# A change to a kernel

A Trainium2 kernel in raw Bass. Each change is traced through the code before it is run; then its result is given, and at the end why.

## The inputs

From the reference program:

~~~python
kernel_name = 'mk_sandwich_d1_jaxref_r4_050e3d'
_drawn_inputs = setup_inputs
def setup_inputs(seed: int=0):
    np.random.seed(seed)
    _w = jnp.asarray
    def _L0_attn_setup():
        import jax, jax.numpy as jnp
        import numpy as np
        H = 1024
        D = H // 4
        key = jax.random.key(seed)
        k1, k2, k3, k4, k5 = jax.random.split(key, 5)
        x = jax.random.normal(k1, (4, 1024, H), dtype=jnp.float32)
        s_in = 1.0 / np.sqrt(H)
        Wqkv = jax.random.normal(k2, (H, 3 * D), dtype=jnp.float32) * s_in
        bqkv = jax.random.normal(k3, (3 * D,), dtype=jnp.float32) * 0.01
        Wo = jax.random.normal(k4, (D, H), dtype=jnp.float32) * (1.0 / np.sqrt(D))
        bo = jax.random.normal(k5, (H,), dtype=jnp.float32) * 0.01
        return {'x': x, 'Wqkv': Wqkv, 'bqkv': bqkv, 'Wo': Wo, 'bo': bo}
    _L0_attn_in = _L0_attn_setup()
    def _L0_ffn_setup():
        import jax, jax.numpy as jnp
        import numpy as np
        D = 1024
        F = 2752
        B, S = (4, 512)
        key = jax.random.key(seed)
        k_x, k_g, k_u, k_d = jax.random.split(key, 4)
        scale = 0.02
        return {'x': jax.random.normal(k_x, (B, S, D), dtype=jnp.float32), 'W_gate': jax.random.normal(k_g, (F, D), dtype=jnp.float32) * scale, 'W_up': jax.random.normal(k_u, (F, D), dtype=jnp.float32) * scale, 'W_down': jax.random.normal(k_d, (D, F), dtype=jnp.float32) * scale}
    _L0_ffn_in = _L0_ffn_setup()
    _d = {'L0_attn_x': _L0_attn_in['x'], 'L0_attn_Wqkv': _L0_attn_in['Wqkv'], 'L0_attn_bqkv': _L0_attn_in['bqkv'], 'L0_attn_Wo': _L0_attn_in['Wo'], 'L0_attn_bo': _L0_attn_in['bo'], 'L0_ffn_W_gate': _L0_ffn_in['W_gate'], 'L0_ffn_W_up': _L0_ffn_in['W_up'], 'L0_ffn_W_down': _L0_ffn_in['W_down']}
    _x0 = _d['L0_attn_x']
    _d['L0_attn_x'] = jax.random.normal(jax.random.fold_in(jax.random.key(seed), 1), (1, 2048, 1024), dtype=_x0.dtype)
    del _x0
    return _d
def setup_inputs(seed=0):
    import zlib
    import numpy as np
    out = dict(_drawn_inputs(seed))
    spreads = {}
    factors = {}
    for name, (base, spread) in spreads.items():
        noise = np.random.default_rng([zlib.crc32(name.encode()), seed]).standard_normal(out[name].shape)
        drawn = base * np.exp(spread * noise) if base else spread * noise
        out[name] = jnp.asarray(drawn.astype(out[name].dtype))
    for name, factor in factors.items():
        out[name] = (out[name] * factor).astype(out[name].dtype)
    return out
~~~

## The kernel

This version passes the check below. Parts that the changes do not touch are left out, as marked.

~~~python
import concourse.bass as bass
from concourse import mybir
F32 = mybir.dt.float32
F32R = mybir.dt.float32r
ACT = mybir.ActivationFunctionType
ALU = mybir.AluOpType
AX = mybir.AxisListType
P = 128
S = 2048
C = 1024
D = 256
F = 2752
EPS = 1e-5
BANK = 512
KC = C // P
KD = D // P
WT = 3 * KD
TILES = S // P
BLOCK = 512
TPB = BLOCK // P
BLOCKS = S // BLOCK
FULL = F // P
REST = F - FULL * P
# ... lines 24 to 29 left out
POOL_K = 3
DVE_K = KC - POOL_K
HIGH, LOW = 0, 1
KH = KC // 2
# ... lines 34 to 42 left out
LNT = TILES - TPB
# ... lines 44 to 112 left out
def transformer_block(nc, x, xt, wqkv, bqk, bv, wo, bo, wffn, out):
# ... lines 114 to 121 left out
    rows_first = at("rows_first", 0, [TPB, C])
    x_tile = at("x_tile", 16, [TPB, C])
    wqkv_raw = at("wqkv_raw", 48, [WT, KC, P])
    xt_f32 = at("xt_f32", 112, [KC, BLOCK])
    norm_rows = at("norm_rows", 128, [2, BLOCK])
    x_rows = at("x_rows", 136, [TPB, C])
# ... lines 128 to 156 left out
    res = at("res", 144, [TPB, C])
# ... lines 158 to 182 left out
    ps = nc.alloc_psum_tensor("ps", [P, 8, BANK], F32)
# ... lines 184 to 190 left out
    stats_dram = nc.dram_tensor("stats_dram", [BLOCKS, 2, BLOCK], F32)
    sem = nc.alloc_semaphore
    class Norm:
        def __init__(self, name, places):
# ... lines 195 to 198 left out
            self.rstd = tiny(name + "_rstd", [places])
            self.stats_done = sem(name + "_stats_done")
# ... lines 201 to 203 left out
    norm_x = Norm("norm_x", TPB)
    norm_a = Norm("norm_a", 1)
    norm_l = Norm("norm_l", 1)
    norm_y = Norm("norm_y", TPB)
    ident_cleared, ident_ready, scalars_set = sem("ident_cleared"), sem("ident_ready"), sem("scalars_set")
    bqkv_loaded, bo_loaded = sem("bqkv_loaded"), sem("bo_loaded")
    wqkv_loaded = [sem(f"wqkv_loaded{m}") for m in range(WT)]
    wqkv_high, wqk_low, wv_low = sem("wqkv_high"), sem("wqk_low"), sem("wv_low")
    wo_loaded, wo_high, wo_low = sem("wo_loaded"), sem("wo_high"), sem("wo_low")
    x_half_loaded = [sem(f"x_half_loaded{h}") for h in range(HALF)]
    x_loaded = [sem(f"x_loaded{i}") for i in range(1, TPB)]
# ... lines 215 to 220 stand in the diff
    v_ready, v_halved, v_summed = sem("v_ready"), sem("v_halved"), sem("v_summed")
    v_high, v_low = sem("v_high"), sem("v_low")
    q_high, q_low, s_ready = sem("q_high"), sem("q_low"), sem("s_ready")
    bank_maxed, row_maxed, max_negated = sem("bank_maxed"), sem("row_maxed"), sem("max_negated")
    exp_done, sum_done, sum_inverted = sem("exp_done"), sem("sum_done"), sem("sum_inverted")
    pt_ready, pt_high, pt_low = sem("pt_ready"), sem("pt_high"), sem("pt_low")
    pv_ready, o_halved, o_ready = sem("pv_ready"), sem("o_halved"), sem("o_ready")
    ot_ready, ot_high, ot_low = sem("ot_ready"), sem("ot_high"), sem("ot_low")
    a_ready, a_copied, a_normed = sem("a_ready"), sem("a_copied"), sem("a_normed")
    x_res_loaded, x1_ready = sem("x_res_loaded"), sem("x1_ready")
    x1_stored, x1n_done = sem("x1_stored"), sem("x1n_done")
    xq_ready, xq_evicted, xq_stored = sem("xq_ready"), sem("xq_evicted"), sem("xq_stored")
    xp_loaded, xs_done, xs_stored, t1_loaded = sem("xp_loaded"), sem("xs_done"), sem("xs_stored"), sem("t1_loaded")
    wdt_ready, wdt_stored = sem("wdt_ready"), sem("wdt_stored")
    wgt_stored = sem("wgt_stored")
# ... lines 236 to 242 stand in the diff
    t_ready, rest_t_ready = sem("t_ready"), sem("rest_t_ready")
    w_high, w_low, slot_used = sem("w_high"), sem("w_low"), sem("slot_used")
    rest_silued, rest_done, rest_cleared = sem("rest_silued"), sem("rest_done"), sem("rest_cleared")
    e1_done, u2_done, u3_done = sem("e1_done"), sem("u2_done"), sem("u3_done")
    c22_done, c11_done, c21_done, c12_done = sem("c22_done"), sem("c11_done"), sem("c21_done"), sem("c12_done")
    silu_done, h_done, s_done, hsp_stored = sem("silu_done"), sem("h_done"), sem("s_done"), sem("hsp_stored")
    d_copied, d_added, c21_copied, tile_done = sem("d_copied"), sem("d_added"), sem("c21_copied"), sem("tile_done")
    res_loaded = [sem(f"res_loaded{i}") for i in range(TPB)]
    last_res_loaded = sem("last_res_loaded")
    yn_done, y_summed, out_stored = sem("yn_done"), sem("y_summed"), sem("out_stored")
    def cols(i, width=P):
        return bass.ds(i * width, width) if type(i) is not int else slice(i * width, (i + 1) * width)
    def three(pe, dst, stat, mov, first, last, reread=False):
        pe.matmul(dst, stat(HIGH), mov(HIGH), start=first, stop=False, skip_group_check=reread)
        pe.matmul(dst, stat(HIGH), mov(LOW), start=False, stop=False, skip_group_check=reread)
        return pe.matmul(dst, stat(LOW), mov(HIGH), start=False, stop=last, skip_group_check=reread)
# ... lines 259 to 272 left out
    def piece(tile, h, part=None):
        if part is None:
# ... lines 275 to 292 left out
    def e1_of(P_, p):
        return e1_first if P_ == 0 and p == 0 else e1[p % 2]
    def bank_of(P_, p, j):
        if P_ == 0 and p == 0 and j == 1:
            return 0
        return 4 * (p % 2) + (0, 2, 1, 3, 0, 2, 3)[j]
    with nc.Block() as block:
        @block.sync
        def _(sp):
            for h in range(HALF):
# ... lines 303 to 345 stand in the diff
            block_normed(BLOCKS - 1)
            sp.dma_start(wo_raw[:], wo[:, :, :]).then_inc(wo_loaded, 16)
            sp.wait_ge(v_low, TILES)
            sp.dma_start(bo_sb[:], bo[:, :]).then_inc(bo_loaded, 16)
            def load_residual(t):
                sp.dma_start(x_res[:], x[t * P:(t + 1) * P, :]).then_inc(x_res_loaded, 16)
            def store_x1(t):
                sp.wait_ge(x1_ready, t + 1)
                sp.dma_start(x1_dram[t * P:(t + 1) * P, :], x1_of(t)).then_inc(x1_stored, 16)
            def next_residual(t):
# ... lines 356 to 378 left out
            def load_pair(p, buffer=None):
                buffer = pair_buffer(p) if buffer is None else buffer
# ... lines 381 to 469 left out
            def load_operand(n):
# ... lines 471 to 473 left out
                elif n == FIRST_DOWN[0]:
                    sp.wait_ge(w_low, pair_last(0, PAIRS - 2, range(PRODS)) + 1)
                elif n == FIRST_DOWN[0] + RING // 2:
# ... lines 477 to 480 left out
                elif key[0] == "d":
# ... lines 482 to 485 left out
                    elif kind == "q":
# ... lines 487 to 498 left out
            def load_late(i):
                sp.dma_start(res[:, 1, :], x1_dram[row_block(BLOCKS - 1, i), :]).then_inc(late_loaded, 16)
            def load_res(P_, T, i, place):
                sp.dma_start(res[:, place, :], x1_dram[row_block(2 * P_ + T, i), :]).then_inc(res_loaded[place], 16)
# ... lines 503 to 506 left out
            for p in range(PAIRS):
# ... lines 508 to 514 left out
                elif p + 1 < PAIRS:
                    store_sums(p + 1)
                i = late_tile(p, LATE_STORE)
                if i is not None:
                    for g in range(2):
                        store_xq(LNT + i, g, res[:, 1, cols(g, BLOCK)].rearrange("p (k t) -> p k t", k=KH))
                i = late_tile(p, LATE_LOAD)
                if i is not None:
                    if i == 0:
                        sp.wait_ge(x1_stored, 16 * TILES)
                    sp.wait_ge(xq_stored, 32 * (LNT + i))
# ... lines 526 to 608 left out
        def _(pool):
# ... lines 610 to 615 left out
            pool.wait_ge(scalars_set, 1)
            def rstd(norm, n, i):
                pool.wait_ge(norm.moments_done, n + 1)
                pool.tensor_tensor(norm.var_eps[:, i:i + 1], norm.moments[:, 1, i:i + 1], eps[:],
                                   ALU.add).then_inc(norm.eps_added, 1)
                pool.wait_ge(norm.eps_added, n + 1)
                pool.tensor_tensor(norm.rstd[:, i:i + 1], norm.var_eps[:, i:i + 1], minus_half[:],
                                   ALU.pow).then_inc(norm.rstd_done, 1)
            def sum_x1(t):
                pool.wait_ge(x_res_loaded, x_res_count(t))
# ... lines 626 to 640 stand in the diff
                rstd(norm_x, n, n % TPB)
            for d in range(KD):
# ... lines 643 to 653 stand in the diff
                if k > 0:
                    pool.wait_ge(wdt_stored, 16 * k)
                pool.tensor_tensor(tt[:, TT1, :], w_raw[:, raw + Q12, :], w_raw[:, raw + Q11, :],
                                   ALU.subtract).then_inc(wdt_ready, 1)
                pool.tensor_tensor(tt[:, TT3, :], w_raw[:, raw + Q22, :], w_raw[:, raw + Q12, :],
                                   ALU.subtract).then_inc(wdt_ready, 1)
                pool.wait_ge(wdt_ready, 4 * k + 1)
                pool.tensor_tensor(tt[:, TT2, :], w_raw[:, raw + Q22, :], tt[:, TT1, :],
                                   ALU.subtract).then_inc(wdt_ready, 1)
                pool.wait_ge(wdt_ready, 4 * k + 3)
# ... lines 664 to 669 left out
            def pair_sums(p, buffer=None):
                raw = 4 * (pair_buffer(p) if buffer is None else buffer)
                n = sum_rank(p)
                if buffer is None:
# ... lines 674 to 713 left out
            def attend(t):
# ... lines 715 to 717 left out
                if 3 <= t < TILES - 1:
                    rstd(norm_l, t - 3, 0)
# ... lines 720 to 728 left out
                rstd(norm_a, t - 2, 0)
# ... lines 730 to 767 left out
            def sum_y(P_, T, i):
                n = 8 * P_ + 4 * T + i
                pool.wait_ge(yn_done, n + 1)
                if P_ == 1 and T == 1:
                    pool.wait_ge(last_res_loaded, 16)
                    rows = last_res[:, i, :]
                else:
# ... lines 775 to 781 left out
                    rows = res[:, place, :]
                y = y_all[:, 2 * T:2 * T + 2, i, :]
                pool.tensor_tensor(y, y, rows.rearrange("p (h n) -> p h n", h=HALF), ALU.add).then_inc(y_summed, 1)
            def rstd_y(P_, T, i):
                rstd(norm_y, 8 * P_ + 4 * T + i, i)
# ... lines 787 to 793 left out
            for t in (TILES - 2, TILES - 1):
                rstd(norm_a, t, 0)
                sum_x1(t)
            for p in range(PAIRS):
# ... lines 798 to 801 left out
                if late_tile(p, LATE_STATS) is not None:
                    rstd(norm_l, LNT + late_tile(p, LATE_STATS), 0)
# ... lines 804 to 818 left out
                rstd_y(1, 1, i)
        @block.scalar
        def _(act):
            def split_wqkv(m):
                act.wait_ge(wqkv_loaded[m], 16)
                if m < 2 * KD:
                    dst = wqk[:, HIGH, :, cols(m)]
                else:
                    dst = wv[:, :, HIGH, cols(m - 2 * KD)]
                act.copy(dst, wqkv_raw[:, m, :, :]).then_inc(wqkv_high, 1)
            def xt_group(n, i, g):
# ... lines 830 to 835 stand in the diff
                else:
                    act.wait_ge(v_ready, n + 1)
                act.copy(xn_t[:, HIGH, 4 * g:4 * g + 4, cols(i)],
                         xt_f32[:, 4 * g:4 * g + 4, cols(i)]).then_inc(xt_high, 1)
            def qk_out(b):
                for m in range(2 * KD):
                    act.wait_ge(qk_ready, b * (2 * KD) + (m + 1))
                    d = m % KD
                    if m < KD:
                        act.activation(q_t[:, d, cols(b, BLOCK)], ps[:, m, :], ACT.Identity,
                                       bias=bqk_sb[:, m:m + 1]).then_inc(q_copied, 1)
                    else:
                        act.activation(k_t[:, d, HIGH, cols(b, BLOCK)], ps[:, m, :], ACT.Identity,
                                       bias=bqk_sb[:, m:m + 1]).then_inc(k_high, 1)
            def v_out(n, i):
                act.wait_ge(v_summed, n + 1)
                act.copy(v[:, n, HIGH, :], v_sum[:, i % 2, :]).then_inc(v_high, 1)
            for i in range(TPB):
                xt_group(i, i, 0)
                xt_group(i, i, 1)
                if i == 0:
                    split_wqkv(0)
# ... lines 858 to 871 stand in the diff
            act.wait_ge(wo_loaded, 16)
            act.wait_ge(xt_low, 2 * TILES)
            act.copy(wo_sb[:, HIGH, :, :], wo_raw[:]).then_inc(wo_high, 1)
            qk_out(BLOCKS - 1)
            def q_split(t):
                if type(t) is not int or t > 0:
                    act.wait_ge(s_ready, t * 4)
                else:
                    act.wait_ge(q_copied, KD * BLOCKS)
                act.copy(q_tile[:, HIGH, :, :], q_t[:, :, cols(t)]).then_inc(q_high, 1)
            def ot_split(t):
                act.wait_ge(ot_ready, t + 1)
                act.copy(o_t[:, HIGH, :, :], ps[:, 7, 0:D].rearrange("p (k t) -> p k t", k=KD)).then_inc(ot_high, 1)
            def pt_split(t, g, bank):
                act.wait_ge(pt_ready, t * 4 + (g + 1))
                act.copy(probs_t[:, HIGH, 4 * g:4 * g + 4, :],
                         ps[:, bank, :].rearrange("p (k t) -> p k t", k=4)).then_inc(pt_high, 1)
            def exponentials(t):
                act.wait_ge(max_negated, t + 1)
                for g in range(4):
                    act.activation(probs[:, cols(g, BANK)], ps[:, g, :], ACT.Exp, bias=neg_max[:],
                                   scale=float(D) ** -0.5, accum_out=bank_sum[:, g:g + 1]).then_inc(exp_done, 1)
            def o_out(t):
                act.wait_ge(sum_inverted, t + 1)
                act.wait_ge(pv_ready, t + 1)
                act.activation(o_half[:], ps[:, 6, D:2 * D], ACT.Copy, scale=inv_sum[:]).then_inc(o_halved, 1)
            def evict_xq(u, g):
                act.wait_ge(xq_ready, 2 * u + g + 1)
                if u < LNT:
# ... lines 901 to 904 left out
                    dst = xt_tile[u % 2][:, KH * g:KH * g + KH, :]
                    bank = 7
                else:
                    dst = res[:, 1, cols(g, BLOCK)].rearrange("p (k t) -> p k t", k=KH)
                    bank = late_bank(g)
                act.copy(dst, ps[:, bank, :].rearrange("p (k t) -> p k t", k=KH)).then_inc(xq_evicted, 1)
            def high(n):
# ... lines 912 to 920 left out
                elif key[0] == "r":
# ... lines 922 to 925 left out
                else:
# ... lines 927 to 929 left out
                    elif p == 1:
# ... lines 931 to 933 left out
                act.copy(operand(n, HIGH), source(n)).then_inc(w_high, 1)
# ... lines 935 to 944 left out
            def split_high_half(P_, slot, h):
                if P_ == 1 and slot in (S1, S2, S3, S4):
                    act.wait_ge((s1_done, s2_done, s3_done, s4_done)[(S1, S2, S3, S4).index(slot)], h + 1)
                elif h == 0:
# ... lines 949 to 951 left out
                act.copy(piece(xc[slot], h, HIGH), piece(xc_raw[slot], h)).then_inc(xc_high, 1)
            def attend(t):
# ... lines 954 to 962 left out
                if t == TILES - 1:
                    act.wait_ge(xs_stored, 64 * TPB)
                    act.wait_ge(xq_stored, 32 * (LNT - 1))
# ... lines 966 to 972 left out
            first = (BLOCKS - 1) * TPB
# ... lines 974 to 995 left out
            def copy_m1(P_, p):
                gp = P_ * PAIRS + p
                act.wait_ge(slot_used, used(P_, (p, 0)))
                if gp == 0:
                    act.wait_ge(xq_stored, 32 * LNT)
# ... lines 1001 to 1004 left out
                act.copy(e1_of(P_, p)[:], ps[:, 4 * (p % 2), :]).then_inc(e1_done, 1)
# ... lines 1006 to 1015 left out
            def gates(P_):
                for key in gate_order(P_):
# ... lines 1018 to 1044 left out
                    if P_ == 0 and j == 5:
                        for g, stage in enumerate((LATE_NORM, LATE_MORE)):
                            if late_tile(p, stage) is not None:
                                evict_xq(LNT + late_tile(p, stage), g)
            def copy_out(P_, i, k):
# ... lines 1050 to 1054 left out
                dst = (YC11, YC22, YC12)[i - 1]
                act.copy(y_all[:, dst, k, :], ps[:, (4, 0, 4)[i - 1] + k, :]).then_inc(d_copied, 1)
# ... lines 1057 to 1073 left out
            for i in range(TPB):
                act.wait_ge(slot_used, used_step(0, STEPS - 1))
                act.copy(y_all[:, YC21, i, :], ps[:, 4 + i, :]).then_inc(c21_copied, 1)
# ... lines 1077 to 1079 left out
        def _(dve):
            def row_stats(norm, i, src):
                for h in range(HALF):
                    dve.bn_stats(norm.stats[:, i, h, :], src[:, cols(h, BANK)]).then_inc(norm.stats_done, 1)
            def stats_in(norm, n):
                dve.wait_ge(norm.stats_done, n * 2 + 2)
            def moments(norm, i):
                dve.bn_aggr(norm.moments[:, :, i], norm.stats[:, i, :, :]).then_inc(norm.moments_done, 1)
            def normed(norm, n, i, src, done):
                dve.wait_ge(norm.rstd_done, n + 1)
                dve.tensor_scalar(src, src, norm.moments[:, 0, i:i + 1], norm.rstd[:, i:i + 1],
                                  ALU.subtract, ALU.mult).then_inc(done, 1)
            def low(dst, src, high):
                return dve.tensor_tensor(dst, src, high.bitcast(F32), ALU.subtract)
            def x_stats(i):
                dve.wait_ge(x_loaded[i - 1], 16)
                row_stats(norm_x, i, x_tile[:, i, :])
            def x_normed(n, i):
                normed(norm_x, n, i, x_tile[:, i, :], xn_done)
            def split_wqk(m):
                dve.wait_ge(wqkv_high, m + 1)
                low(wqk[:, LOW, :, cols(m)], wqkv_raw[:, m, :, :], wqk[:, HIGH, :, cols(m)]).then_inc(wqk_low, 1)
            def xt_group(n, i, g):
                dve.wait_ge(xt_high, n * 2 + (g + 1))
                k = slice(4 * g, 4 * g + 4)
                low(xn_t[:, LOW, k, cols(i)], ps[:, 4 + 2 * (i % 2) + g, :].rearrange("p (k t) -> p k t", k=4),
                    xn_t[:, HIGH, k, cols(i)]).then_inc(xt_low, 1)
            def centre(b, k):
# ... lines 1108 to 1114 stand in the diff
                dve.wait_ge(xt_high, n * 2 + (g + 1))
                k = slice(4 * g, 4 * g + 4)
                low(xn_t[:, LOW, k, cols(i)], xt_f32[:, k, cols(i)], xn_t[:, HIGH, k, cols(i)]).then_inc(xt_low, 1)
            def k_split(b):
                for d in range(KD):
                    dve.wait_ge(k_high, b * KD + (d + 1))
                    m = KD + d
                    dve.scalar_tensor_tensor(out=k_t[:, d, LOW, cols(b, BLOCK)], in0=ps[:, m, :],
                                             scalar=bqk_sb[:, m:m + 1],
                                             in1=k_t[:, d, HIGH, cols(b, BLOCK)].bitcast(F32),
                                             op0=ALU.add, op1=ALU.subtract).then_inc(k_low, 1)
            def v_add(n, i):
                dve.wait_ge(v_ready, n + 1)
                bank = ps[:, 4 + i, :]
                dve.tensor_tensor(v_half[:], bank[:, D:2 * D], bv_sb[:], ALU.add).then_inc(v_halved, 1)
                dve.wait_ge(v_halved, n + 1)
                dve.tensor_tensor(v_sum[:, i % 2, :], bank[:, 0:D], v_half[:], ALU.add).then_inc(v_summed, 1)
# ... lines 1132 to 1154 stand in the diff
                k_split(b)
                for i in range(TPB):
                    v_add(b * TPB + i, i)
                    v_split(b * TPB + i, i)
            for h in range(HALF):
                dve.wait_ge(x_half_loaded[h], 16)
                dve.bn_stats(norm_x.stats[:, 0, h, :], x_tile[:, 0, cols(h, BANK)]).then_inc(norm_x.stats_done, 1)
            stats_in(norm_x, 0)
            moments(norm_x, 0)
            def x_moments(i):
                x_stats(i)
                stats_in(norm_x, i)
                moments(norm_x, i)
            def both_groups(i):
                xt_group(i, i, 0)
                xt_group(i, i, 1)
            x_moments(1)
            x_normed(0, 0)
            x_moments(2)
            x_normed(1, 1)
            both_groups(0)
            x_normed(2, 2)
            split_wqk(0)
            both_groups(1)
            x_moments(3)
            both_groups(2)
# ... lines 1181 to 1198 stand in the diff
            def q_split(t):
                dve.wait_ge(q_high, t + 1)
                low(q_tile[:, LOW, :, :], q_t[:, :, cols(t)], q_tile[:, HIGH, :, :]).then_inc(q_low, 1)
            def invert_sum(t):
                dve.wait_ge(exp_done, t * 4 + 4)
                dve.reduce_sum(row_sum[:], bank_sum[:], AX.X).then_inc(sum_done, 1)
                dve.wait_ge(sum_done, t + 1)
                dve.reciprocal(inv_sum[:], row_sum[:]).then_inc(sum_inverted, 1)
            def ot_split(t):
                dve.wait_ge(ot_high, t + 1)
# ... lines 1209 to 1224 left out
            def a_out(t, h):
                if t >= TILES - 2:
                    dve.wait_ge(xq_ready, 2 * (LNT - 2 + t - (TILES - 2)) + 2)
# ... lines 1228 to 1240 left out
            def a_norm(t):
                normed(norm_a, t, 0, x1_of(t), a_normed)
# ... lines 1243 to 1279 left out
            def x1_norm(t, g):
                u = t - 3
                if g == 1:
                    dve.wait_ge(x1_ready, u + 1)
                    row_stats(norm_l, 0, x1_tile)
                if g == 2:
                    stats_in(norm_l, u)
                    moments(norm_l, 0)
                if g == 3:
                    if u > 1:
                        dve.wait_ge(xq_ready, 2 * (u - 1))
                    dve.wait_ge(norm_l.rstd_done, u + 1)
                    dve.tensor_scalar(x1n[:, u % 2, :], x1_tile[:], norm_l.moments[:, 0, 0:1], norm_l.rstd[:, 0:1],
                                      ALU.subtract, ALU.mult).then_inc(x1n_done, 1)
            def attend(t):
# ... lines 1295 to 1304 left out
                if t >= 2:
                    dve.wait_ge(x_res_loaded, t * 16 - 16)
                    if 3 <= t < last:
                        dve.wait_ge(x1n_done, t - 2)
# ... lines 1309 to 1318 left out
            first = (BLOCKS - 1) * TPB
# ... lines 1320 to 1344 left out
            def rest_mult(P_, b):
                dve.wait_ge(rest_silued, 2 * P_ + b + 1)
                rows = slice(REST, P)
                dve.tensor_tensor(h_rest[rows, b, :], h_rest[rows, b, :], ps[rows, 2 + b, :],
                                  ALU.mult).then_inc(rest_done, 1)
            def sum_c21(P_, p, other):
                gp = P_ * PAIRS + p
                dst = hs[:, HA21, :] if is_up(p) else gs[:, YC21, :]
                dve.tensor_tensor(dst, ps[:, 4 * (p % 2) + 2, :], other[:], ALU.add).then_inc(c21_done, 1)
                if is_up(p):
                    dve.wait_ge(c21_done, gp + 1)
                    dve.wait_ge(silu_done, silu_count(P_, p - 1, 3))
                    dve.tensor_tensor(dst, dst, gs[:, YC21, :], ALU.mult).then_inc(h_done, 1)
            def post(P_, p, j):
# ... lines 1359 to 1369 left out
                if j == 3:
# ... lines 1371 to 1379 left out
                    dst = hs[:, HA22, :] if is_up(p) else gs[:, YC22, :]
                    dve.tensor_tensor(dst, bank, u3[:], ALU.add).then_inc(c22_done, 1)
                    if is_up(p):
                        dve.wait_ge(c22_done, gp + 1)
                        dve.wait_ge(silu_done, silu_count(P_, p - 1, 2))
                        dve.tensor_tensor(dst, dst, gs[:, YC22, :], ALU.mult).then_inc(h_done, 1)
# ... lines 1386 to 1391 left out
                if j == 6:
                    dve.wait_ge(slot_used, used(P_, (p, 6)))
                    dst = hs[:, HA12, :] if is_up(p) else gs[:, YC12, :]
                    dve.tensor_tensor(dst, bank, u2[:], ALU.add).then_inc(c12_done, 1)
                    if is_up(p):
                        dve.wait_ge(c12_done, gp + 1)
                        dve.wait_ge(silu_done, silu_count(P_, p - 1, 4))
                        dve.tensor_tensor(dst, dst, gs[:, YC12, :], ALU.mult).then_inc(h_done, 1)
# ... lines 1400 to 1404 left out
                dve.tensor_tensor(hs[:, HA11, :], gs[:, YC11, :], gs[:, YC12, :], ALU.mult).then_inc(h_done, 1)
                dve.wait_ge(silu_done, silu_count(P_, MIXED, 2))
                dve.tensor_tensor(hs[:, HA21, :], gs[:, YC21, :], gs[:, YC22, :], ALU.mult).then_inc(h_done, 1)
            def late_norm(p, j):
                i = late_tile(p, LATE_STATS)
                if i is not None and j == 0:
                    dve.wait_ge(late_loaded, 16 * i + 16)
                    row_stats(norm_l, 0, res[:, 1, :])
                if i is not None and j == 1:
                    stats_in(norm_l, LNT + i)
# ... lines 1415 to 1421 stand in the diff
                    a_out(last, 1)
                if j == 1:
                    a_stats(last - 1)
                    a_moments(last - 1)
                if j == 3:
                    a_norm(last - 1)
                    a_stats(last)
                if j == 6:
                    a_moments(last)
                    a_norm(last)
# ... lines 1432 to 1460 left out
            def d_add(P_, i, k):
                dve.wait_ge(slot_used, used_step(P_, i * KP - 1))
                dst = y_all[:, (YC12, YC22, YC11)[i - 4], k, :]
                dve.wait_ge(d_copied, 12 * P_ + (8, 4, 0)[i - 4] + k + 1)
                dve.tensor_tensor(dst, ps[:, (0, 4, 0)[i - 4] + k, :], dst, ALU.add).then_inc(d_added, 1)
            def y_stats(P_, T, i):
# ... lines 1467 to 1473 left out
                for h in range(HALF):
                    dve.bn_stats(norm_y.stats[:, i, h, :], sources[h]).then_inc(norm_y.stats_done, 1)
# ... lines 1476 to 1478 left out
            def y_norm(P_, T, i):
                dve.wait_ge(norm_y.rstd_done, 8 * P_ + 4 * T + i + 1)
                y = y_all[:, 2 * T:2 * T + 2, i, :]
                dve.tensor_scalar(y, y, norm_y.moments[:, 0, i:i + 1], norm_y.rstd[:, i:i + 1],
# ... lines 1483 to 1521 left out
            def last_stats(i, h):
# ... lines 1523 to 1528 left out
                dve.bn_stats(norm_y.stats[:, i, h, :], src).then_inc(norm_y.stats_done, 1)
            def last_norm(i, h, done=None):
                src = y_all[:, YC22, i, :] if h else ps[:, 4 + i, :]
                op = dve.tensor_scalar(y_all[:, YC21 + h, i, :], src, norm_y.moments[:, 0, i:i + 1],
                                       norm_y.rstd[:, i:i + 1], ALU.subtract, ALU.mult)
                if done is not None:
# ... lines 1535 to 1537 left out
            for i in range(TPB):
                last_stats(i, 0)
                dve.wait_ge(norm_y.stats_done, 2 * (8 + TPB) + TPB + i + 1)
# ... lines 1541 to 1550 left out
                    for h in range(HALF):
                        dve.wait_ge(yn_done, 8 + TPB + i + 1 + h)
                        y = y_all[:, YC21 + h, i, :]
                        dve.tensor_tensor(y, y, last_res[:, i, cols(h, BANK)], ALU.add).then_inc(y_summed, 1)
        @block.tensor
        def _(pe):
            pe.wait_ge(ident_ready, 1)
            def transposes(bank, k0, src, count):
                for j in range(count):
                    last = pe.transpose(ps[:, bank, cols(j)], src[:, cols(k0 + j)], ident[:])
                return last
# ... lines 1562 to 1570 stand in the diff
                pe.wait_ge(wqk_low, m + 1)
                for k in range(KC):
                    last = three(pe, ps[:, m, :], lambda p: wqk[:, p, k, cols(m)], lambda p: xn_t[:, p, k, :],
                                 k == 0, k == KC - 1)
                last.then_inc(qk_ready, 1)
            def qk(b):
                for k in range(KC):
                    if k % 4 == 0:
                        pe.wait_ge(xt_low, b * (2 * TPB) + (2 * TPB - 1 + k // 4))
                    last = three(pe, ps[:, 0, :], lambda p: wqk[:, p, k, cols(0)], lambda p: xn_t[:, p, k, :],
                                 k == 0, k == KC - 1)
                last.then_inc(qk_ready, 1)
                for m in range(1, 2 * KD):
                    qk_piece(m, b)
            def first_piece(h, g):
                for k in range(4 * g, 4 * g + 4):
                    last = three(pe, ps[:, 0, cols(h, BLOCK // 2)], lambda p: wqk[:, p, k, cols(0)],
                                 lambda p: xn_t[:, p, k, cols(h, BLOCK // 2)], k == 0, k == KC - 1)
# ... lines 1589 to 1598 stand in the diff
                                     start=False, stop=k == KC - 1)
                    if k == KC // 2 - 1:
                        last.then_inc(v_halfway, 1)
                last.then_inc(v_ready, 1)
            for i in range(TPB - 1):
                xt_group(i, 0)
                xt_group(i, 1)
            pe.wait_ge(wqk_low, 1)
            pe.wait_ge(xt_low, TPB)
            for g in (0, 1):
                first_piece(0, g)
            for g in (0, 1):
                xt_group(TPB - 1, g)
            for g in (0, 1):
                pe.wait_ge(xt_low, 2 * TPB - 1 + g)
                last = first_piece(1, g)
# ... lines 1615 to 1621 stand in the diff
                qk(b + 1)
            def scores(t, g):
                for d in range(KD):
                    last = three(pe, ps[:, g, :], lambda p: q_tile[:, p, d, :],
                                 lambda p: k_t[:, d, p, cols(g, BANK)], d == 0, d == KD - 1)
                last.then_inc(s_ready, 1)
            def transpose_probs(g, bank):
                transposes(bank, 4 * g, probs, 4).then_inc(pt_ready, 1)
            def transpose_output(t):
                pe.wait_ge(o_ready, t + 1)
# ... lines 1632 to 1645 left out
            def transpose_x1n(u, g):
                if g == 0:
                    pe.wait_ge(x1n_done, u + 1)
# ... lines 1649 to 1651 left out
            def attend(t):
                older = t >= 2
                pe.wait_ge(q_low, t + 1)
                for g in range(4):
# ... lines 1656 to 1663 left out
                    elif not older:
# ... lines 1665 to 1679 left out
            project_v(BLOCKS - 1, 0)
            pe.wait_ge(k_low, KD * BLOCKS)
# ... lines 1682 to 1684 left out
            for i in range(1, TPB):
                project_v(BLOCKS - 1, i)
# ... lines 1687 to 1708 left out
            pe.wait_ge(xq_evicted, 2 * LNT)
# ... lines 1710 to 1716 left out
            def product(P_, p, j):
# ... lines 1718 to 1732 left out
                if p > 1:
# ... lines 1734 to 1740 left out
                    if j == 2:
                        pe.wait_ge(u2_done, gp - 1)
                        for g, stage in enumerate((LATE_NORM, LATE_MORE)):
                            if P_ == 0 and late_tile(p - 2, stage) is not None:
                                pe.wait_ge(xq_evicted, 2 * (LNT + late_tile(p - 2, stage)) + g + 1)
# ... lines 1746 to 1749 left out
                if j == 5 and gp > 0:
                    pe.wait_ge(u3_done, gp + 1)
                if j == 6:
                    pe.wait_ge(c22_done, gp + 1)
                pe.wait_ge(w_low, n + 1)
                starts = (0, 1, 2, 3, 5) if gp == 0 else (0, 1, 2, 3)
                for c in range(KH):
                    mm = three(pe, ps[:, bank_of(P_, p, j), :], lambda h: operand(n, h)[:, cols(c)],
                               lambda h: xc[XC_OF[j]][:, h, c, :], j in starts and c == 0, c == KH - 1, j != 2)
                mm.then_inc(slot_used, 1)
# ... lines 1760 to 1766 stand in the diff
                for p, j in gate_order(P_):
                    if p == "r":
                        rest(P_, j)
                        if P_ == 0 and j == 0:
                            transpose_output(last_tile)
                        continue
                    product(P_, p, j)
                    if P_ == 0 and p == 0 and j == 0:
                        pe.wait_ge(ot_low, TILES)
                        pe.wait_ge(a_copied, HALF * last_tile)
                        project_output(0)
                        project_output(1)
                    if P_ == 0 and j == 4:
                        for g, stage in enumerate((LATE_NORM, LATE_MORE)):
                            if late_tile(p, stage) is not None:
# ... lines 1782 to 1816 left out
def kernel(**inputs):
# ... lines 1818 to 1840 left out
    arrays = {
        "x": a["L0_attn_x"].reshape(S, C),
        "xt": a["L0_attn_x"].reshape(BLOCKS, BLOCK, KC, P).transpose(0, 3, 2, 1),
# ... lines 1844 to 1858 left out
~~~

## The check

Each version is built for the chip and then run in the instruction-level simulator with its race detector on. The run must end, and the outputs must be finite and agree with the reference within bounds. A version can fail by a data race, a semaphore race, a deadlock, NaN or inf, wrong values, a read of memory that it has not written, or a refusal by the build. The simulator fills memory that was never written with NaN and refuses most reads of bytes that still belong to an earlier tile.

## Change 1, to the kernel above

~~~diff
--- before.py
+++ after.py
@@ -215,6 +215,7 @@
     xn_done, xt_ready, xt_high, xt_low = sem("xn_done"), sem("xt_ready"), sem("xt_high"), sem("xt_low")
     rows_first_loaded, rows_loaded, xt_loaded = sem("rows_first_loaded"), sem("rows_loaded"), sem("xt_loaded")
     stats_stored, norm_rows_loaded = sem("stats_stored"), sem("norm_rows_loaded")
+    xt_staged = sem("xt_staged")
     xt_centred, xt_normed, v_halfway = sem("xt_centred"), sem("xt_normed"), sem("v_halfway")
     xt_centred_pool, xt_normed_pool = sem("xt_centred_pool"), sem("xt_normed_pool")
     qk_ready, q_copied, k_high, k_low = sem("qk_ready"), sem("q_copied"), sem("k_high"), sem("k_low")
@@ -236,7 +237,7 @@
     xc_loaded = [sem(f"xc_loaded{i}") for i in range(7)]
     s1_done, s2_done, s3_done, s4_done = sem("s1_done"), sem("s2_done"), sem("s3_done"), sem("s4_done")
     xc_high, a11_low, xc_low = sem("xc_high"), sem("a11_low"), sem("xc_low")
-    late_loaded, late_normed = sem("late_loaded"), sem("late_normed")
+    late_loaded = sem("late_loaded")
     rest_loaded = sem("rest_loaded")
     w_loaded = [sem("w_loaded0"), sem("w_loaded1")]
     tile_loaded = [sem(f"tile_loaded{i}") for i in range(RING)]
@@ -303,43 +304,44 @@
                 sp.dma_start(x_tile[:, 0, cols(h, BANK)], x[0:P, cols(h, BANK)]).then_inc(x_half_loaded[h], 16)
             for i in range(1, TPB):
                 sp.dma_start(x_tile[:, i, :], x[i * P:(i + 1) * P, :]).then_inc(x_loaded[i - 1], 16)
-            def load_rows(b, dst, loaded):
+            def load_rows(b):
                 rows = x[b * BLOCK:(b + 1) * BLOCK, :].rearrange("(p i) c -> p i c", i=TPB)
-                sp.dma_start(dst[:], rows).then_inc(loaded, 16)
+                sp.dma_start(x_rows[:], rows).then_inc(rows_loaded, 16)
             def load_wqkv(m):
                 sp.dma_start(wqkv_raw[:, m, :, :], wqkv[m]).then_inc(wqkv_loaded[m], 16)
             def store_stats(b):
                 sp.wait_ge(norm_x.rstd_done, b * TPB + TPB)
+                if b > 2:
+                    sp.wait_ge(stats_stored, 32 * (b - 2))
                 for part, stat in ((0, norm_x.moments[:, 0, :]), (1, norm_x.rstd[:, :])):
                     sp.dma_start(stats_dram[b, part, :].rearrange("(p i) -> p i", i=TPB),
                                  stat).then_inc(stats_stored, 16)
             def block_normed(b):
-                sp.wait_ge(xt_normed, b * DVE_K)
-                sp.wait_ge(xt_normed_pool, b * POOL_K)
+                sp.wait_ge(xt_normed, (b - 1) * DVE_K)
+                sp.wait_ge(xt_normed_pool, (b - 1) * POOL_K)
             def load_norm_rows(b):
-                sp.wait_ge(stats_stored, b * 32)
+                sp.wait_ge(stats_stored, (b - 1) * 32)
                 sp.dma_start(norm_rows[:], stats_dram[b].partition_broadcast(P)).then_inc(norm_rows_loaded, 16)
             def load_transposed(b, h):
                 k = cols(h, KC // 2)
                 sp.dma_start(xt_f32[:, k, :], xt[b, :, k, :]).then_inc(xt_loaded, 16)
             load_wqkv(0)
             load_wqkv(1)
-            load_rows(1, rows_first, rows_first_loaded)
+            for i in range(TPB):
+                sp.dma_start(rows_first[:, i, :],
+                             x[BLOCK + i * P:BLOCK + (i + 1) * P, :]).then_inc(rows_first_loaded, 16)
             sp.dma_start(bqk_sb[:], bqk[:, :]).then_inc(bqkv_loaded, 16)
             sp.dma_start(bv_sb[:], bv[:, :]).then_inc(bqkv_loaded, 16)
             for m in range(2, WT):
                 load_wqkv(m)
-            load_rows(2, x_rows, rows_loaded)
-            load_transposed(1, 0)
-            store_stats(1)
-            load_transposed(1, 1)
-            load_norm_rows(1)
+            load_rows(2)
             for b in range(2, BLOCKS):
                 store_stats(b)
-                block_normed(b - 1)
+                if b > 2:
+                    block_normed(b - 1)
                 load_norm_rows(b)
                 if b < BLOCKS - 1:
-                    load_rows(b + 1, x_rows, rows_loaded)
+                    load_rows(b + 1)
                 sp.wait_ge(xt_low, b * (2 * TPB))
                 for h in (0, 1):
                     load_transposed(b, h)
@@ -626,15 +628,15 @@
                 pool.wait_ge(a_normed, t + 1)
                 pool.tensor_tensor(x1_of(t), x1_of(t), x_res_of(t), ALU.add).then_inc(x1_ready, 1)
             def norm_share(b):
-                pool.wait_ge(xt_loaded, b * 32)
-                pool.wait_ge(norm_rows_loaded, b * 16)
+                pool.wait_ge(xt_loaded, (b - 1) * 32)
+                pool.wait_ge(norm_rows_loaded, (b - 1) * 16)
                 for j in range(POOL_K):
                     k = DVE_K + j
                     pool.tensor_tensor(xt_f32[:, k, :], xt_f32[:, k, :], norm_rows[:, 0, :],
                                        ALU.subtract).then_inc(xt_centred_pool, 1)
                 for j in range(POOL_K):
                     k = DVE_K + j
-                    pool.wait_ge(xt_centred_pool, b * POOL_K + (j + 1 - POOL_K))
+                    pool.wait_ge(xt_centred_pool, (b - 2) * POOL_K + j + 1)
                     pool.tensor_tensor(xt_f32[:, k, :], xt_f32[:, k, :], norm_rows[:, 1, :],
                                        ALU.mult).then_inc(xt_normed_pool, 1)
             for n in range(2 * TPB):
@@ -643,11 +645,10 @@
                 pool.wait_ge(wqkv_high, 2 * KD + d + 1)
                 pool.tensor_tensor(wv[:, :, LOW, cols(d)], wqkv_raw[:, 2 * KD + d, :, :],
                                    wv[:, :, HIGH, cols(d)].bitcast(F32), ALU.subtract).then_inc(wv_low, 1)
-            with pool.Fori(1, BLOCKS - 1) as b:
+            for b in range(2, BLOCKS):
+                for i in range(TPB):
+                    rstd(norm_x, b * TPB + i, i)
                 norm_share(b)
-                for i in range(TPB):
-                    rstd(norm_x, b * TPB + (TPB + i), i)
-            norm_share(BLOCKS - 1)
             def down_sums(k):
                 raw = 4 * (k % 2)
                 pool.wait_ge(w_loaded[k % 2], 32 * (k // 2 + 1))
@@ -830,6 +831,10 @@
                 act.wait_ge(xt_ready, n * 2 + (g + 1))
                 act.copy(xn_t[:, HIGH, 4 * g:4 * g + 4, cols(i)],
                          ps[:, 4 + 2 * (i % 2) + g, :].rearrange("p (k t) -> p k t", k=4)).then_inc(xt_high, 1)
+            def xt_stage(i, g):
+                act.wait_ge(xt_ready, 2 * (TPB + i) + (g + 1))
+                act.copy(xt_f32[:, 4 * g:4 * g + 4, cols(i)],
+                         ps[:, 4 + 2 * (i % 2) + g, :].rearrange("p (k t) -> p k t", k=4)).then_inc(xt_staged, 1)
             def xt_piece(n, i, g):
                 if g == 0:
                     act.wait_ge(v_halfway, n + 1)
@@ -858,14 +863,19 @@
             for m in range(1, WT):
                 split_wqkv(m)
             act.wait_ge(bqkv_loaded, 32)
-            act.wait_ge(norm_x.stats_done, 2 * 2 * TPB)
-            with act.Fori(0, BLOCKS - 1) as b:
+            for i in range(TPB):
+                xt_stage(i, 0)
+                xt_stage(i, 1)
+            for b in range(BLOCKS - 1):
                 qk_out(b)
-                act.wait_ge(xt_normed, b * DVE_K + DVE_K)
+                if b == 0:
+                    act.wait_ge(xt_staged, 2 * TPB)
+                else:
+                    act.wait_ge(xt_normed, b * DVE_K)
                 for i in range(TPB):
                     xt_piece(b * TPB + i, i, 0)
-                    if i == 0:
-                        act.wait_ge(xt_normed_pool, b * POOL_K + POOL_K)
+                    if b > 0 and i == 0:
+                        act.wait_ge(xt_normed_pool, b * POOL_K)
                     xt_piece(b * TPB + i, i, 1)
                 for i in range(TPB):
                     v_out(b * TPB + i, i)
@@ -1108,7 +1118,7 @@
                 dve.tensor_tensor(xt_f32[:, k, :], xt_f32[:, k, :], norm_rows[:, 0, :],
                                   ALU.subtract).then_inc(xt_centred, 1)
             def scale(b, k):
-                dve.wait_ge(xt_centred, b * DVE_K + (k + 1 - DVE_K))
+                dve.wait_ge(xt_centred, (b - 2) * DVE_K + k + 1)
                 dve.tensor_tensor(xt_f32[:, k, :], xt_f32[:, k, :], norm_rows[:, 1, :],
                                   ALU.mult).then_inc(xt_normed, 1)
             def xt_piece(n, i, g):
@@ -1132,23 +1142,27 @@
             def v_split(n, i):
                 dve.wait_ge(v_high, n + 1)
                 low(v[:, n, LOW, :], v_sum[:, i % 2, :], v[:, n, HIGH, :]).then_inc(v_low, 1)
-            def project(b, more):
-                if more:
+            def project(b):
+                if b < BLOCKS - 2:
                     dve.wait_ge(rows_loaded, b * 16 + 16)
                     dve.wait_ge(norm_x.moments_done, b * TPB + 2 * TPB)
                     for i in range(TPB):
                         row_stats(norm_x, i, x_rows[:, i, :])
                     stats_in(norm_x, b * TPB + (3 * TPB - 1))
-                dve.wait_ge(xt_loaded, b * 32 + 32)
-                dve.wait_ge(norm_rows_loaded, b * 16 + 16)
-                centre(b + 1, 0)
-                if more:
+                if b > 0:
+                    dve.wait_ge(xt_loaded, b * 32)
+                    dve.wait_ge(norm_rows_loaded, b * 16)
+                    centre(b + 1, 0)
+                else:
+                    dve.wait_ge(xn_done, 2 * TPB)
+                if b < BLOCKS - 2:
                     for i in range(TPB):
                         moments(norm_x, i)
-                for k in range(1, DVE_K):
-                    centre(b + 1, k)
-                for k in range(DVE_K):
-                    scale(b + 1, k)
+                if b > 0:
+                    for k in range(1, DVE_K):
+                        centre(b + 1, k)
+                    for k in range(DVE_K):
+                        scale(b + 1, k)
                 for i in range(TPB):
                     xt_piece(b * TPB + (TPB + i), i, 0)
                     xt_piece(b * TPB + (TPB + i), i, 1)
@@ -1181,18 +1195,26 @@
             x_normed(3, 3)
             both_groups(3)
             split_wqk(1)
-            dve.wait_ge(rows_first_loaded, 16)
-            for i in range(TPB):
+            def second_block(i):
+                dve.wait_ge(rows_first_loaded, 16 * i + 16)
                 row_stats(norm_x, i, rows_first[:, i, :])
-                if i == TPB // 2:
-                    split_wqk(2)
                 stats_in(norm_x, TPB + i)
                 moments(norm_x, i)
+            def second_normed(i):
+                normed(norm_x, TPB + i, i, rows_first[:, i, :], xn_done)
+            second_block(0)
+            second_block(1)
+            second_normed(0)
+            second_normed(1)
+            split_wqk(2)
+            second_block(2)
+            second_block(3)
+            second_normed(2)
+            second_normed(3)
             split_wqk(3)
             dve.wait_ge(bqkv_loaded, 32)
-            with dve.Fori(0, BLOCKS - 2) as b:
-                project(b, True)
-            project(BLOCKS - 2, False)
+            for b in range(BLOCKS - 1):
+                project(b)
             dve.wait_ge(wo_high, 1)
             low(wo_sb[:, LOW, :, :], wo_raw[:], wo_sb[:, HIGH, :, :]).then_inc(wo_low, 1)
             k_split(BLOCKS - 1)
@@ -1415,7 +1437,7 @@
                     moments(norm_l, 0)
                 i = late_tile(p, LATE_NORM)
                 if i is not None and j == 0:
-                    normed(norm_l, LNT + i, 0, res[:, 1, :], late_normed)
+                    normed(norm_l, LNT + i, 0, res[:, 1, :], x1n_done)
             def last_attention_tiles(j):
                 if j == 0:
                     a_out(last, 0)
@@ -1562,9 +1584,12 @@
             def xt_group(i, g):
                 if g == 0:
                     pe.wait_ge(xn_done, i + 1)
-                if i > 1:
+                if TPB + 1 < i:
+                    pe.wait_ge(xt_staged, (i - TPB) * 2 + (g - 3))
+                elif i > 1:
                     pe.wait_ge(xt_low, i * 2 + (g - 3))
-                transposes(4 + 2 * (i % 2) + g, 4 * g, x_tile[:, i, :], 4).then_inc(xt_ready, 1)
+                rows = x_tile[:, i, :] if i < TPB else rows_first[:, i - TPB, :]
+                transposes(4 + 2 * (i % 2) + g, 4 * g, rows, 4).then_inc(xt_ready, 1)
             def qk_piece(m, b=None):
                 if b is not None and m >= KD:
                     pe.wait_ge(k_low, b * KD + (m + 1 - 2 * KD))
@@ -1589,10 +1614,10 @@
                 return last
             def project_v(b, i):
                 bank = ps[:, 4 + i, :]
-                if type(b) is int:
+                if b > 0:
                     pe.wait_ge(v_summed, (b - 1) * TPB + i + 1)
-                elif i == 0:
-                    pe.wait_ge(xt_centred, b * DVE_K + 1)
+                else:
+                    pe.wait_ge(xt_staged, TPB + i + 1)
                 for k in range(KC):
                     pe.matmul(bank, xn_t[:, HIGH, k, cols(i)], wv[:, k, :, :], start=k == 0, stop=False)
                     last = pe.matmul(bank[:, 0:D], xn_t[:, LOW, k, cols(i)], wv[:, k, HIGH, :],
@@ -1615,7 +1640,11 @@
             last.then_inc(qk_ready, 1)
             for m in range(1, 2 * KD):
                 qk_piece(m)
-            with pe.Fori(0, BLOCKS - 1) as b:
+                if m < 3:
+                    for i in (2 * m, 2 * m + 1):
+                        for g in (0, 1):
+                            xt_group(TPB - 2 + i, g)
+            for b in range(BLOCKS - 1):
                 pe.wait_ge(wv_low, KD)
                 for i in range(TPB):
                     project_v(b, i)
@@ -1760,7 +1789,7 @@
             def transpose_late(i, g):
                 p = 4 * i + LATE_NORM + g
                 if g == 0:
-                    pe.wait_ge(late_normed, i + 1)
+                    pe.wait_ge(x1n_done, LNT + i + 1)
                 pe.wait_ge(u2_done, p + 1)
                 transposes(4 * (p % 2) + 1, KH * g, res[:, 1, :], KH).then_inc(xq_ready, 1)
             def gates(P_):
~~~

### Trace

1. Hunks in order.
 - New semaphore `xt_staged`; `late_normed` dropped.
 - SP: `load_rows` fixed to `x_rows`; `rows_first` loaded by four DMAs onto `rows_first_loaded`; block 1's `store_stats`, `load_transposed` and `load_norm_rows` removed; counts shifted by one block; a wait added in `store_stats`.
 - Pool: `norm_share` counts shifted; loop now runs b = 2, 3, rstd first.
 - ACT: new `xt_stage` copies PSUM banks 4–7 to `xt_f32`; `stats_done` wait removed; loop unrolled.
 - DVE: `scale` count, `project`, `second_block`, `second_normed`.
 - Late norm increments `x1n_done`.
 - PE: `xt_group` for tiles 4–7, `project_v` waits, loop unrolled, `transpose_late` wait.

2. Semaphore budget: one added, one removed, so the number is unchanged.

3. Layout of `rows_first`. It was loaded as `"(p i) c -> p i c"`, row 4p+i. Now slot i holds rows `BLOCK + i * P` onward, in natural order. The transposed column `cols(i)` of `xt_f32` must be token i*128+t of the block, as `xt` has it. That agrees. `x_rows` keeps the (p i) order, and `stats_dram` is written in the same order.

4. Arrival of `rows_first`. The loop issues four DMAs, each `.then_inc(rows_first_loaded, 16)`, with no wait between them. The consumer is `dve.wait_ge(rows_first_loaded, 16 * i + 16)`, thresholds 16, 32, 48, 64, followed by `row_stats(norm_x, i, rows_first[:, i, :])`. Does 16 mean that slot 0 has landed? The Trainium skill's DMA page says that, for a DMA using all 16 SDMA engines as these 128-partition loads do, the 16 increments come one per SDMA engine as each finishes its share, that completion is not FIFO per issuing engine, and that two DMAs in flight on one semaphore let an earlier threshold be met by the later DMA's early increments. With four in flight, a count of 16 may be 12 from slot 0 and 4 from slot 1. Nothing else orders the DMAs: SP goes straight on to `bqk_sb`. DVE does wait for other things first (`split_wqk(1)`), but those name other semaphores and do not prove slot 0 landed. The neighbouring loads differ: `x_loaded` and `wqkv_loaded` are lists with one semaphore per DMA, and `bqkv_loaded` is shared but waited only at its full 32. The old code waited 16 for a single DMA. i = 3 (64, the full total) is sound here. This is a wait that different increments can meet. The finding stays open to the end.

5. Statistics of block 1. `second_block(0)`: stats_done ≥ 10, then `moments(norm_x, 0)`. Pool's rstd n = 4 waits moments_done 5, and `second_normed(0)` waits rstd_done 5. Two blocks precede two normals, and Pool needs only those moments, so no cycle. The in-place write to `rows_first` follows `stats_in`, so its reader has finished.

6. PE `xt_group` for i = 4–7. After m = 1 come tiles 4 and 5, after m = 2 tiles 6 and 7. Tile 4, g = 0: xn_done ≥ 5, xt_low ≥ 5, which is tile 2 group 0, the last reader of bank 4. Tile 5, g = 1: xt_low ≥ 8, tile 3 group 1, bank 7. Tile 6, g = 0: xt_staged ≥ 1, the staging of tile 4's bank 4. Tile 7, g = 1: xt_staged ≥ 4, bank 7. Banks 0–3 hold the q/k sums, so there is no overlap.

7. Could this lock up? At m = 1 PE needs wqk_low 2, produced before `second_block(0)`. At m = 2 wqk_low 3 follows `second_normed(1)`, which needs no PE work past block 0. ACT finishes `split_wqkv` for all m, then stages as xt_ready reaches 9 to 16. `split_wqk(3)` follows `second_normed(3)`, and PE's m = 3 comes after. Every edge points forward.

8. `project_v(0, i)` writes bank 4+i after xt_staged ≥ 5+i. Tile 6 empties banks 4 and 5 at counts 5 and 6, tile 7 banks 6 and 7 at 7 and 8. For b ≥ 1 the wait is v_summed (b-1)*4+i+1, the exact last reader of that bank.

9. The removed ACT wait on `stats_done` kept `qk_out` off while `rows_first` was being read. Now `xt_stage` waits up to xt_ready 16 ahead of `qk_out(0)` on ACT, which covers PE's reads and the DVE reads before them. What else lies at address 0 is left out.

10. `xt_f32` for block 1: ACT writes it, waits xt_staged 8, then `xt_piece` copies it. DVE's low follows xt_high. SP reloads it for b = 2 after xt_low 16, which is all of block 1's lows.

11. `project` by hand. b = 0: rows_loaded 16, moments_done 8, stats_done 24, then xn_done 8 before block 2's moments overwrite values that `second_normed` reads. b = 1: rows_loaded 32, xt_loaded 32, norm_rows_loaded 16; the last implies block 2's statistics stores completed, so overwriting moments is safe. b = 2: xt_loaded 64, norm_rows_loaded 32, no statistics. `scale` thresholds start at 1 for b = 2 and at DVE_K+1 for b = 3.

12. Pool: rstd n = 8–11, then `norm_share(2)` at 32 and 16; rstd 12–15 need moments_done 13–16 from DVE's `project(1)`, whose `centre(2, 0)` does not depend on Pool's `norm_share`. SP: `store_stats(2)` waits rstd_done 12, `load_norm_rows(2)` waits 32, `block_normed(2)` waits DVE_K and POOL_K, `load_norm_rows(3)` waits 64. `stats_stored` is waited at totals that include every store issued so far, unlike step 4. The last `block_normed(3)` waits 2*DVE_K, which matches two normalised blocks.

13. Late tiles: `x1_norm` supplies u = 0–11, LNT = 12 increments; late tile i makes it 13+i, equal to `LNT + i + 1`. All come from DVE in program order.

14. Weighing. The banks, the renumbered counts and the order of waits hold up. The one fault is step 4: the partial thresholds 16 and 32 on `rows_first_loaded` with four DMAs in flight. It follows from code structure, not from timing: a detector checking which increments can satisfy a wait meets it at `second_block(0)`. The same gap also leaves the `rows_first` reads unordered against the DMA writes, but the ambiguous wait is the more direct description and comes first. Values would probably be right in a simulated run, as the loads are early. The forecast is a semaphore race, with some doubt over whether the detector treats DMAs of one queue as ordered.

Verdict before the run: it fails with a semaphore race (chance of passing: 20 in 100).

### Result

The version failed with a semaphore race.

~~~text
SemaphoreRace: DVE (I-5366) waits for semaphore $142 rows_first_loaded >= 16, which can be met by SP (I-146) (incremented it to 16) and also by SP (I-149) (incremented it to 64): on hardware the wait may pass after either.
~~~

## Trying a fix

Step 4 found this fault. The message's DVE wait is `second_block(0)`; SP's I-146 (to 16) and I-149 (to 64) are the first and last of the four `rows_first` DMAs. Waiting for their total, 64, counts every increment and needs no further semaphores.

~~~diff
--- before.py
+++ after.py
@@ -1197,5 +1197,5 @@
             split_wqk(1)
             def second_block(i):
-                dve.wait_ge(rows_first_loaded, 16 * i + 16)
+                dve.wait_ge(rows_first_loaded, 16 * TPB)
                 row_stats(norm_x, i, rows_first[:, i, :])
                 stats_in(norm_x, TPB + i)
~~~

All four waits now need 64, which only the completed set of DMAs supplies, so slots 0 to 3 have landed before any read. SP issues those loads without waiting for DVE, so the later start closes no cycle. The natural row order, the staging and the semaphore total stay as they were. The remaining risk is a second fault hidden behind this one, in the staged banks, the renumbered counts or the memory at address 0. Chance of passing: 85 in 100.

The patched version passed the check.

The run confirms that waiting for the full 64 removes the reported race, with the four loads and natural row order kept; the patched version was not run on a chip. It cures the fault. It gives up the overlap of early slots' statistics with later slots' loads: `second_block(0)` now waits for all four, so the same wait in the other three calls adds nothing. The check that it passed reported no other wait of this kind.

## Why change 1 failed

The deciding rule is in the Trainium skill's DMA page: DMAs in flight on one semaphore can together pass a partial threshold early, while the full total proves that every slot landed. Before the change one DMA carried all of `rows_first`, so its wait for 16 was already the full total.

On a chip the values could be wrong: `row_stats` might read slots not yet landed. The page reports stale reads measured for this pattern on trn2. This kernel was not run there.

The trace in hindsight. The right cause was reached, and step 4 decided it. Recounted, the waits in steps 5, 6, 8, 11 and 12 match the code.

The result settles the doubt in step 14: for this wait the detector does not take the increments of these DMAs of one queue as ordered. The failing run does not test the rest, but the patched version passed with the bank, staging and renumbered waits of steps 5 to 13 unchanged. Step 9 rested partly on the left-out layout at address 0, and step 13 partly on left-out lines of `x1_norm`'s caller. That values would probably be right was a guess, and no run of the failing version tested it.

To carry over. When several DMAs, parts of one load or not, are issued on the same semaphore without waits between them, check every wait for a partial threshold: of that semaphore's counts, only their full total proves that the data of any one of them has landed, so wait for that total, give each slot its own semaphore, or let one DMA carry all.
